# A change to a kernel

A Trainium2 kernel in raw Bass. Each change is traced through the code before it is run; then its result is given, and at the end why.

## The inputs

The reference program's inputs, by name, type and shape:

~~~text
L0_attn_x: float32 [8, 256, 128]
L0_attn_w_qkv: float32 [128, 384]
L0_attn_w_out: float32 [128, 128]
L0_attn_b_out: float32 [128]
L0_attn_void_q: float32 [1, 16, 1, 8]
L0_attn_void_k: float32 [1, 16, 1, 8]
L0_attn_void_v: float32 [1, 16, 1, 8]
L0_attn_attention_trace: float32 [16, 1, 1]
L0_attn_temperature_factor: float32 [16, 1, 1]
L0_ffn_Wqkv: float32 [6, 128, 3072]
L0_ffn_q_scale: float32 [6, 64]
L0_ffn_k_scale: float32 [6, 64]
L0_ffn_Wo: float32 [6, 1024, 128]
L0_ffn_ln_g: float32 [6, 128]
L0_ffn_ln_b: float32 [6, 128]
L0_ffn_W1: float32 [6, 128, 682]
L0_ffn_b1: float32 [6, 682]
L0_ffn_W2: float32 [6, 341, 128]
L0_ffn_b2: float32 [6, 128]
~~~

## The kernel

This version passes the check below. Parts that the changes do not touch are left out, as marked.

~~~python
from contextlib import ExitStack
import numpy as np
import concourse.bass as bass
from concourse import mybir
F32 = mybir.dt.float32
F32R = mybir.dt.float32r
BF16 = mybir.dt.bfloat16
ALU = mybir.AluOpType
ACT = mybir.ActivationFunctionType
AX_X = mybir.AxisListType.X
P = 128
B, N, D = 8, 256, 128
TT = N // P
TILES = B * TT
GH, GD = 16, 8
NK = N + 1
GU = TT * GH // 2
DEPTH, H, DH, WIN = 6, 16, 64, 32
INNER = H * DH
NG = 4
HG = H // NG
GC = HG * DH
PR = HG // 2
NW = P // WIN
ITERS = DEPTH * B
FI = int(D * 4 * 2 / 3)
FCH = [(0, 128), (128, 128), (256, FI - 256)]
QKV = 3 * INNER
PIECE = QKV // B
LN_PARTS = ((0, TT), (TT, TILES))
LN_EXP = "natural_log_exp_and_others"
NORM_G = 2.0 ** 10
NVEC = 9
# ... lines 34 to 41 left out
    scale = base[None, :] ** power[:, None]
    scale = np.concatenate([scale, scale], -1)
# ... lines 44 to 67 left out
def bass_dual_attention(nc: bass.Bass, A: dict, out: bass.AP):
    with ExitStack() as ctx:
        def sb(name, shape, dt=F32):
            return ctx.enter_context(nc.sbuf_tensor(name, shape, dt))
        PS = ctx.enter_context(nc.psum_tensor("PS", [P, 8, 512], F32))
# ... lines 73 to 94 left out
        w_raw = sb("w_raw", [P, 2 * QKV])
# ... lines 96 to 101 left out
        rinv = sb("rinv", [P, 2, TT * HG])
        ss = sb("ss", [P, 16])
        ssm = sb("ssm", [P, 2, 16])
        ssl = sb("ssl", [P, 2, 16])
        guess = sb("guess", [P, 2, 16])
# ... lines 107 to 121 left out
        def part(n):
            taken[0] += n
            return arena[:, taken[0] - n:taken[0]]
# ... lines 125 to 146 left out
        pr = part(1024).rearrange("p (u h t k) -> p u h t k", u=2, t=TT, h=HG)
# ... lines 148 to 151 left out
        wh_flat = wh[:, :, :, :].rearrange("p u a n -> p (u a n)")
        wl_flat = wl[:, :, :, :].rearrange("p u a n -> p (u a n)")
        names = """ld_x ld_const ld_gw ld_vec ld_raw ld_wo ld_w1 ld_w2 st_out
        vec_clear zeroed cleared ones_set mask_set temp_set spread_mm qscale_set voidk_set ln_step ln_guess g_bias ln_sq xn_t state_set rot_set
        g_k_mm g_k g_kz g_q_mm g_q g_x g_v_mm g_v g_s g_mx g_sub g_exp g_void g_pt g_pT g_o g_oT g_tok g_tokev g_num g_acc
        g_den g_att g_attT_mm g_attT g_y g_res
        split_hi split_lo xh_set xl_set s_qk s_v sq_set v_set ss_set ssm_set ssl_set guess_set nw1_set nw2_set nw3_set rn_set t1_set t2_set add_set qn_set
        tq_mm tk_mm qT_set kz_set s_mm mx_set sub_set exp_set sum_set inv_set pn_set pt_mm pT_set o_mm o_set
        f_y f_x1 f_xs2 f_mean f_xc f_sq f_var f_ve f_ln f_guess f_n1 f_n2 f_rs f_xr f_xn f_vec f_hg f_hgc f_gate f_h f_y2
        o_t o_add""".split()
        S = {n: ctx.enter_context(nc.semaphore(n)) for n in names}
        block = ctx.enter_context(nc.Block())
        def unit(i, g, back=0):
            return i + (g - back) // NG, (g - back) % NG
        def done(i, g, back=0):
            return i * NG + (g - back + 1)
        def live(i):
            return not isinstance(i, int) or 0 <= i < ITERS
        def layer_of(i):
            if isinstance(i, int):
                return i // B
            return nc.s_assert_within(i >> 3, 0, DEPTH - 1, skip_runtime_bounds_check_because="iterations end before ITERS")
        def wait(eng, name, value):
            if not isinstance(value, int) or value > 0:
                eng.wait_ge(S[name], value)
        def sweep(eng, body):
            for i in range(4):
                body(i)
            with eng.Fori(4, ITERS) as i:
                body(i)
            for i in range(ITERS, ITERS + 3):
                body(i)
        def gunit(b, c, back=0):
            return b + (c - back) // GU, (c - back) % GU
        def gdone(b, c, back=0):
            return b * GU + (c - back + 1)
        def glive(b):
            return not isinstance(b, int) or 0 <= b < B
        def gsweep(eng, body):
            body(0)
            body(1)
            with eng.Fori(2, B) as b:
                body(b)
            body(B)
        def state(rows, b, shift):
            return xT[rows, bass.ds(b * (N + 1) + 1 - shift, N)]
        lower, upper = slice(0, D // 2), slice(D // 2, D)
        @block.sync
        def _(sp):
# ... lines 201 to 214 left out
            vv_src = A["L0_attn_void_v"].rearrange("a h b d -> (a b) h d")
            sp.dma_start(voidv[:, :, 0:GD], vv_src.to_broadcast([P, GH, GD])).then_inc(S["ld_gw"], 16)
            sp.dma_start(bo, A["L0_attn_b_out"].rearrange("(a d) -> a d", a=1).to_broadcast([P, D])).then_inc(S["ld_gw"], 16)
            sp.dma_start(w_raw[:, 0:QKV], A["L0_ffn_Wqkv"][0]).then_inc(S["ld_raw"], 16)
            hd = DH // 2
            for k, name in enumerate(("L0_ffn_q_scale", "L0_ffn_k_scale")):
                a = A[name].rearrange("(o l) d -> o l d", o=1)
                c = k * DH
                sp.dma_start(gains[:, :, c:c + DH], a.to_broadcast([P, DEPTH, DH])).then_inc(S["ld_vec"], 16)
                sp.dma_start(gains_sw[:, :, c:c + hd], a[:, :, hd:DH].to_broadcast([P, DEPTH, hd])).then_inc(S["ld_vec"], 16)
                sp.dma_start(gains_sw[:, :, c + hd:c + DH], a[:, :, 0:hd].to_broadcast([P, DEPTH, hd])).then_inc(S["ld_vec"], 16)
            vv = vec_all[:, :].rearrange("p (l v) -> p l v", v=NVEC)
            sp.wait_ge(S["vec_clear"], 1)
            with nc.allow_non_contiguous_dma(reason="small vectors"):
                def column(n, k, src):
                    sp.dma_start(vv[0:n, :, k:k + 1], src.rearrange("l (p o) -> p l o", o=1)).then_inc(S["ld_vec"], 16)
                column(P, 0, A["L0_ffn_ln_g"])
                column(P, 1, A["L0_ffn_ln_b"])
                for c, (c0, cn) in enumerate(FCH):
                    for half in range(2):
                        column(cn, 2 + 3 * half + c, A["L0_ffn_b1"][:, half * FI + c0:half * FI + c0 + cn])
                column(P, 8, A["L0_ffn_b2"])
            def load_wo(l):
                sp.dma_start(wo[:, :, :], A["L0_ffn_Wo"][l].rearrange("(c p) n -> p c n", p=P)).then_inc(S["ld_wo"], 16)
            def load_w1(l):
                sp.dma_start(w1[:, :], A["L0_ffn_W1"][l]).then_inc(S["ld_w1"], 16)
            def load_w2(l):
                sp.dma_start(w2[:, 0:2, :], A["L0_ffn_W2"][l][0:2 * P, :].rearrange("(c p) n -> p c n", p=P)).then_inc(S["ld_w2"], 16)
                sp.dma_start(w2[0:FCH[2][1], 2, :], A["L0_ffn_W2"][l][2 * P:FI, :]).then_inc(S["ld_w2"], 16)
            load_wo(0)
            load_w1(0)
            load_w2(0)
            sp.wait_ge(S["ld_raw"], 16)
            sp.dma_start(w_raw[:, QKV:2 * QKV], A["L0_ffn_Wqkv"][1]).then_inc(S["ld_raw"], 16)
            for l in range(1, DEPTH):
                c = (l + 1) % 2 * QKV
                sp.wait_ge(S["ld_raw"], 16 * (l + 1))
                sp.wait_ge(S["split_lo"], B * l)
                sp.dma_start(w_raw[:, c:c + QKV], A["L0_ffn_Wqkv"][(l + 1) % DEPTH]).then_inc(S["ld_raw"], 16)
                sp.wait_ge(S["f_y"], B * l)
                load_wo(l)
# ... lines 256 to 265 left out
        def _(pool):
# ... lines 267 to 278 left out
            for u in range(2):
                last = pool.tensor_tensor(gkz3[:, u * GH:(u + 1) * GH, N], head_col[:, :],
                                          voidk[:, 0:1].to_broadcast([P, GH]), ALU.mult)
            last.then_inc(S["voidk_set"], 1)
            def spread_keys(b, h0):
                if h0 == 0:
                    pool.wait_ge(S["g_k"], b + 1)
                    wait(pool, "g_s", (b - 1) * GU)
                u = b & 1
                dst = gkz[:, bass.ds(u * (GH * NK) + h0 * NK, 4 * NK)].rearrange("p (h k) -> p h k", h=4)
                pool.tensor_tensor(
                    dst[:, :, 0:N], gk.unsqueeze(1).to_broadcast([P, 4, N]),
                    head_col[:, h0:h0 + 4].unsqueeze(2).to_broadcast([P, 4, N]), ALU.mult).then_inc(S["g_kz"], 1)
            for h0 in range(0, GH, 4):
                spread_keys(0, h0)
            def g_body(b, more=True):
                for c in range(GU):
                    j, cj = gunit(b, c, 1)
                    if glive(j):
                        pool.wait_ge(S["g_exp"], gdone(b, c, 1))
                        h0, t = cj // 2 * 2, cj % 2
                        wait(pool, "g_num", j - 1)
                        pool.tensor_copy(gpv[:, bass.ds((j & 1) * (TT * GH) + t * GH + h0, 2)], gp[:, cj % 4, :, N]).then_inc(S["g_void"], 1)
                    if 6 <= c < 10 and glive(b) and more:
                        spread_keys(b + 1, 4 * (c - 6))
            g_body(0)
            g_body(1)
            with pool.Fori(2, B - 1) as b:
                g_body(b)
            g_body(B - 1, more=False)
            g_body(B)
            pool.wait_ge(S["ld_vec"], 16 * 15)
            rot3 = rot[:, :].rearrange("p (l k t n) -> p l k t n", l=DEPTH, k=2, t=TT)
            for l in range(DEPTH):
                for k, gain in enumerate((gains, gains_sw)):
                    last = pool.tensor_tensor(rot3[:, l, k], rot_base[:, k, :, :],
                                              gain[:, l, :].unsqueeze(1).to_broadcast([P, TT, 2 * DH]), ALU.mult)
            last.then_inc(S["rot_set"], 1)
            pool.wait_ge(S["g_res"], B)
            pool.wait_ge(S["g_void"], GU * B)
            pool.memset(kz[:, :, :, :, :], 0.0)
            pool.memset(pT0[:, :, :], 0.0)
            pool.memset(pT1[:, :, :], 0.0).then_inc(S["cleared"], 1)
            def body(i):
                for g in range(NG):
                    j, gj = unit(i, g, 1)
                    if live(j):
                        k, n = gj % 2, done(i, g, 1)
                        pool.wait_ge(S["ssm_set"], n)
                        pool.wait_ge(S["guess_set"], n)
                        pool.tensor_tensor(newton[:, 0, :], guess[:, k, :], guess[:, k, :], ALU.mult).then_inc(S["nw1_set"], 1)
                        pool.wait_ge(S["nw1_set"], n)
                        pool.tensor_tensor(newton[:, 1, :], newton[:, 0, :], ssm[:, k, :], ALU.mult).then_inc(S["nw2_set"], 1)
                        pool.wait_ge(S["nw2_set"], n)
                        pool.tensor_tensor(newton[:, 2, :], newton[:, 1, :], one_half[:, :], ALU.add).then_inc(S["nw3_set"], 1)
                        pool.wait_ge(S["nw3_set"], n)
                        pool.tensor_tensor(rn[:, k, :], newton[:, 2, :], guess[:, k, :], ALU.mult).then_inc(S["rn_set"], 1)
                    j3, g3 = unit(i, g, 3)
                    if live(j3):
                        k = g3 % 2
                        p2 = pr[:, k].rearrange("p h t k -> p (h t) k")
                        pool.wait_ge(S["inv_set"], done(i, g, 3))
                        pool.tensor_tensor(p2, p2, rinv[:, k, :].unsqueeze(2).to_broadcast([P, TT * HG, 2 * WIN]),
                                           ALU.mult).then_inc(S["pn_set"], 1)
                    if live(j):
                        k = gj % 2
                        pool.wait_ge(S["add_set"], done(i, g, 1))
                        pool.wait_ge(S["rn_set"], done(i, g, 1))
                        wait(pool, "tk_mm", done(i, g, 3))
                        for q in range(2):
                            dst, src = (a[:, k, :].rearrange("p (t u n) -> p t u n", t=TT, u=2)[:, :, q].rearrange("p t (h d) -> p t h d", d=DH)
                                        for a in (qn, t1))
                            norm = rn[:, k, :].rearrange("p (t u h) -> p t u h", t=TT, u=2)[:, :, q].unsqueeze(3)
                            pool.tensor_tensor(dst, src, norm.to_broadcast([P, TT, HG, DH]), ALU.mult).then_inc(S["qn_set"], 1)
                    if g == 0 and live(i - 3):
                        f = i - 3
                        for c, (_, n) in enumerate(FCH):
                            pool.wait_ge(S["f_gate"], 3 * f + c + 1)
                            wait(pool, "f_y2", f)
                            pool.tensor_tensor(hT[0:n, c, :], hg[0:n, c, 0:N], hg[0:n, c, N:], ALU.mult).then_inc(S["f_h"], 1)
                    if live(i):
                        k = g % 2
                        pool.wait_ge(S["t2_set"], done(i, g))
                        pool.tensor_tensor(t1[:, k, :], t1[:, k, :], t2, ALU.add).then_inc(S["add_set"], 1)
                    if g == 2 and live(i):
                        c0 = (((i >> 3) + 1) & 1) * QKV + (i & 7) * PIECE
                        pool.wait_ge(S["split_hi"], i + B + 1)
                        pool.tensor_tensor(wl_flat[:, bass.ds(c0, PIECE)], w_raw[:, bass.ds(c0, PIECE)],
                                           wh_flat[:, bass.ds(c0, PIECE)].bitcast(F32), ALU.subtract).then_inc(S["split_lo"], 1)
            sweep(pool, body)
        @block.scalar
        def _(act):
            act.preload_act_table_set(LN_EXP)
            def take_state(b):
                act.wait_ge(S["xn_t"], b + 1)
                act.activation(xT[:, b * (N + 1) + 1:(b + 1) * (N + 1)], PS[:, b % 4, b // 4 * N:(b // 4 + 1) * N], ACT.Copy).then_inc(S["state_set"], 1)
            def take_keys(b):
                act.wait_ge(S["g_k_mm"], b + 1)
                wait(act, "g_kz", 4 * b)
                act.activation(gk, PS[:, 7, 0:N], ACT.Copy).then_inc(S["g_k"], 1)
            for n, (a0, a1) in enumerate(LN_PARTS):
                act.wait_ge(S["ln_step"], 9 * n + 3)
                act.activation(sq_tok[:, a0 * D:a1 * D], xc_tok[:, a0 * D:a1 * D], ACT.Square).then_inc(S["ln_sq"], 1)
                act.wait_ge(S["ln_step"], 9 * n + 5)
                act.activation(stat[:, 1, a0:a1], stat[:, 3, a0:a1], ACT.Ln).then_inc(S["ln_guess"], 1)
                act.wait_ge(S["ln_guess"], 2 * n + 1)
                act.activation(stat[:, 0, a0:a1], stat[:, 1, a0:a1], ACT.Exp, scale=-0.5).then_inc(S["ln_guess"], 1)
                act.wait_ge(S["zeroed"], 1)
                for b in range(a0 // TT, a1 // TT):
# ... lines 388 to 390 left out
            def g_body(b, more=True):
                for c in range(GU):
                    if glive(b) and c == 0:
                        act.wait_ge(S["g_q_mm"], b + 1)
                        act.wait_ge(S["qscale_set"], 1)
                        act.activation(gq, PS[:, 7, 0:N], ACT.Copy, scale=qscale[:, 0:1]).then_inc(S["g_q"], 1)
                        wait(act, "g_v_mm", b)
                        act.activation(xg, state(slice(0, P), b, 0), ACT.Copy).then_inc(S["g_x"], 1)
                    if glive(b) and c == 3:
                        act.wait_ge(S["g_v_mm"], b + 1)
                        wait(act, "g_o", b * GU)
                        if isinstance(b, int) and b == 0:
                            act.wait_ge(S["ones_set"], 1)
                        act.activation(gv[:, :, :, 0:GD], PS[:, 7, 0:N].rearrange("p (t h d) -> p t h d", t=TT, h=GH), ACT.Copy).then_inc(S["g_v"], 1)
                    j, cj = gunit(b, c, 1)
                    if glive(j):
                        act.wait_ge(S["g_sub"], gdone(b, c, 1))
                        act.activation(gp[:, cj % 4], gp[:, cj % 4], ACT.Exp).then_inc(S["g_exp"], 1)
                    j, cj = gunit(b, c, 2)
                    if glive(j):
                        act.wait_ge(S["g_pt"], gdone(b, c, 2))
                        wait(act, "g_o", gdone(b, c, 4))
                        act.activation(gpT[:, cj % 2], PS[:, 4, :], ACT.Copy).then_inc(S["g_pT"], 1)
                    j, cj = gunit(b, c, 3)
                    if glive(j) and cj % 4 == 3:
                        n = cj // 4
                        act.wait_ge(S["g_o"], gdone(b, c, 3))
                        wait(act, "g_tok", 4 * j + n - 1)
                        act.activation(goT[:, n % 2, :], PS[:, 5, 0:N], ACT.Copy).then_inc(S["g_oT"], 1)
                    if c == 10 and glive(b - 1):
                        act.wait_ge(S["g_attT_mm"], b)
                        act.activation(gattT, PS[:, 7, 0:N], ACT.Copy).then_inc(S["g_attT"], 1)
                    if c == 5 and glive(b) and more:
                        take_keys(b + 1)
                    if c == 13 and glive(b):
                        act.wait_ge(S["ld_raw"], 16)
                        act.activation(wh_flat[:, bass.ds(b * PIECE, PIECE)], w_raw[:, bass.ds(b * PIECE, PIECE)], ACT.Copy).then_inc(S["split_hi"], 1)
            g_body(0)
            g_body(1)
# ... lines 430 to 433 left out
            def lead_state(i):
                b = i & (B - 1)
                act.wait_ge(S["state_set"], i + 1)
                act.activation(xh[lower, :], state(lower, b, 0), ACT.Copy)
                act.activation(xh[upper, :], state(upper, b, 1), ACT.Copy).then_inc(S["xh_set"], 1)
            lead_state(0)
            act.wait_ge(S["cleared"], 1)
            def body(i):
                for g in range(NG):
                    if live(i):
                        wait(act, "ss_set", done(i, g, 1))
                        for t in range(TT):
                            act.wait_ge(S["s_qk"], TT * (done(i, g) - 1) + t + 1)
                            act.activation(sq[:, t * 512:(t + 1) * 512], PS[:, t, :], ACT.Square).then_inc(S["sq_set"], 1)
                    j, gj = unit(i, g, 3)
                    if live(j):
                        k = gj % 2
                        act.wait_ge(S["sub_set"], done(i, g, 3))
                        act.activation(pr[:, k].rearrange("p h t k -> p (h t k)"), pr[:, k].rearrange("p h t k -> p (h t k)"),
                                       ACT.Exp).then_inc(S["exp_set"], 1)
                    j, gj = unit(i, g, 4)
                    if live(j):
                        act.wait_ge(S["o_mm"], done(i, g, 4))
                        if gj == 0:
                            wait(act, "f_y", j - 1)
                        dst = oT[:, bass.ds(j & 1, 1), 2 * gj:2 * gj + 2, :].rearrange("p u c n -> p (u c n)")
                        act.activation(dst, PS[:, 2, :], ACT.Copy).then_inc(S["o_set"], 1)
                    j, gj = unit(i, g, 2)
                    if live(j):
                        k = gj % 2
                        act.wait_ge(S["tq_mm"], done(i, g, 2))
                        wait(act, "s_mm", done(i, g, 4))
                        act.activation(qT[:, k].rearrange("p a n -> p (a n)"), PS[:, 3, :], ACT.Copy).then_inc(S["qT_set"], 1)
                        act.wait_ge(S["tk_mm"], done(i, g, 2))
                        kt = PS[:, 4, :].rearrange("p (a n) -> p a n", a=PR)
                        act.activation(kz[0:DH, k, :, 0, WIN:], kt[0:DH], ACT.Copy)
                        act.activation(kz[DH:P, k, :, 1, WIN:], kt[DH:P], ACT.Copy).then_inc(S["kz_set"], 1)
                    if live(i):
                        act.wait_ge(S["s_v"], done(i, g))
                        wait(act, "o_mm", done(i, g, 4))
                        act.activation(v[:, g].rearrange("p t n -> p (t n)"), PS[:, 2, :], ACT.Copy).then_inc(S["v_set"], 1)
                    if g == 1 and live(i - 2):
                        act.wait_ge(S["f_ve"], i - 1)
                        act.activation(rs[:, :], var[:, :], ACT.Ln).then_inc(S["f_ln"], 1)
                        act.wait_ge(S["f_ln"], i - 1)
                        act.activation(rs[:, :], rs[:, :], ACT.Exp, scale=-0.5).then_inc(S["f_guess"], 1)
                    if g == 3 and live(i) and (not isinstance(i, int) or i + 1 < ITERS):
                        act.wait_ge(S["s_v"], done(i, 3))
                        lead_state(i + 1)
                    if g == 0 and live(i - 2):
                        act.wait_ge(S["f_xc"], i - 1)
                        act.activation(xc2, xc, ACT.Square).then_inc(S["f_sq"], 1)
                    if g == 3 and live(i - 2):
                        for c, (_, n) in enumerate(FCH):
                            act.wait_ge(S["f_hgc"], 3 * (i - 2) + c + 1)
                            act.activation(hg[0:n, c, N:], hg[0:n, c, N:], ACT.Gelu, bias=vec[0:n, 5 + c:6 + c]).then_inc(S["f_gate"], 1)
                        act.preload_act_table_set(LN_EXP)
                    j, gj = unit(i, g, 3)
                    if live(j):
                        act.wait_ge(S["pt_mm"], done(i, g, 3))
                        wait(act, "o_mm", done(i, g, 4))
                        src = PS[:, 6, :].rearrange("p (h n) -> p h n", h=HG)
                        for t in range(TT):
                            dst = (pT0, pT1)[t]
                            for w in range(NW):
                                k0, s0, q0 = (w - 1) * WIN, t * 2 * WIN, w * WIN
                                if w == 0:
                                    moves = [(s0 + WIN, WIN, dst, 0, 0)] + [(s0, WIN, pT0, P - WIN, P)] * t
                                elif k0 % (2 * WIN) == 0:
                                    moves = [(s0, 2 * WIN, dst, k0, q0)]
                                else:
                                    moves = [(s0, WIN, dst, k0, q0), (s0 + WIN, WIN, dst, k0 + WIN, q0)]
                                for r, n, to, d0, c0 in moves:
                                    last = act.activation(to[d0:d0 + n, :, c0:c0 + WIN], src[r:r + n, :, q0:q0 + WIN], ACT.Copy)
                        last.then_inc(S["pT_set"], 1)
                    if live(i):
                        act.wait_ge(S["ssm_set"], done(i, g))
                        act.activation(ssl[:, g % 2, :], ssm[:, g % 2, :], ACT.Ln, scale=-2.0).then_inc(S["ssl_set"], 1)
                        act.wait_ge(S["ssl_set"], done(i, g))
                        wait(act, "rn_set", done(i, g, 2))
                        act.activation(guess[:, g % 2, :], ssl[:, g % 2, :], ACT.Exp, scale=-0.5).then_inc(S["guess_set"], 1)
                    if g == 1 and live(i):
                        c0 = (((i >> 3) + 1) & 1) * QKV + (i & 7) * PIECE
                        act.wait_ge(S["ld_raw"], 16 * ((i >> 3) + 2))
                        act.activation(wh_flat[:, bass.ds(c0, PIECE)], w_raw[:, bass.ds(c0, PIECE)], ACT.Copy).then_inc(S["split_hi"], 1)
            sweep(act, body)
        @block.vector
        def _(dve):
            dve.wait_ge(S["ld_gw"], 16 * 7)
            dve.tensor_scalar(temp[:, 3:4], temp[:, 0:1], -1.0, None, ALU.mult).then_inc(S["temp_set"], 1)
            dve.wait_ge(S["temp_set"], 1)
            dve.tensor_tensor(temp[:, 2:3], temp[:, 0:1], temp[:, 3:4], ALU.max).then_inc(S["temp_set"], 1)
            dve.wait_ge(S["temp_set"], 2)
            dve.tensor_tensor(temp[:, 3:4], temp[:, 2:3], temp[:, 1:2], ALU.mult).then_inc(S["temp_set"], 1)
            dve.wait_ge(S["temp_set"], 3)
            dve.tensor_scalar(temp[:, 4:5], temp[:, 3:4], 1.0, 1.0, ALU.add, ALU.max).then_inc(S["temp_set"], 1)
            dve.wait_ge(S["temp_set"], 4)
            dve.reciprocal(temp[:, 5:6], temp[:, 4:5]).then_inc(S["temp_set"], 1)
            x3 = x_tok[:, :].rearrange("p (a d) -> p a d", d=D)
            xc3 = xc_tok.rearrange("p (a d) -> p a d", d=D)
            for n, (a0, a1) in enumerate(LN_PARTS):
                tiles = slice(a0, a1)
                x, xc_part, shape = x3[:, tiles], xc3[:, tiles], [P, a1 - a0, D]
                dve.wait_ge(S["ld_x"], 16 * (n + 1))
                dve.tensor_reduce(stat[:, 0, tiles], x, AX_X, ALU.add).then_inc(S["ln_step"], 1)
                dve.wait_ge(S["ln_step"], 9 * n + 1)
                dve.tensor_scalar(stat[:, 1, tiles], stat[:, 0, tiles], 1.0 / D, None, ALU.mult).then_inc(S["ln_step"], 1)
                dve.wait_ge(S["ln_step"], 9 * n + 2)
                dve.tensor_tensor(xc_part, x, stat[:, 1, tiles].unsqueeze(2).to_broadcast(shape), ALU.subtract).then_inc(S["ln_step"], 1)
                dve.wait_ge(S["ln_sq"], n + 1)
                dve.tensor_reduce(stat[:, 2, tiles], sq_tok[:, a0 * D:a1 * D].rearrange("p (a d) -> p a d", d=D), AX_X, ALU.add).then_inc(S["ln_step"], 1)
                dve.wait_ge(S["ln_step"], 9 * n + 4)
                dve.tensor_scalar(stat[:, 3, tiles], stat[:, 2, tiles], 1.0 / D, 1e-5, ALU.mult, ALU.add).then_inc(S["ln_step"], 1)
                dve.wait_ge(S["ln_guess"], 2 * (n + 1))
                dve.scalar_tensor_tensor(out=stat[:, 1, tiles], in0=stat[:, 0, tiles], scalar=-0.5, in1=stat[:, 0, tiles], op0=ALU.mult, op1=ALU.mult).then_inc(S["ln_step"], 1)
                dve.wait_ge(S["ln_step"], 9 * n + 6)
                dve.tensor_tensor(stat[:, 2, tiles], stat[:, 1, tiles], stat[:, 3, tiles], ALU.mult).then_inc(S["ln_step"], 1)
                dve.wait_ge(S["ln_step"], 9 * n + 7)
                dve.scalar_tensor_tensor(out=stat[:, 1, tiles], in0=stat[:, 2, tiles], scalar=1.5, in1=stat[:, 0, tiles], op0=ALU.add, op1=ALU.mult).then_inc(S["ln_step"], 1)
                dve.wait_ge(S["ln_step"], 9 * n + 8)
                dve.tensor_tensor(xc_part, xc_part, stat[:, 1, tiles].unsqueeze(2).to_broadcast(shape), ALU.mult).then_inc(S["ln_step"], 1)
                if n == 0:
                    dve.wait_ge(S["spread_mm"], 1)
                    dve.tensor_scalar(qscale[:, :], PS[:, 6, 0:1], float(D) ** -0.5, None, ALU.mult).then_inc(S["qscale_set"], 1)
            dve.wait_ge(S["ld_const"], 16 * 5)
            dve.tensor_copy(ident_bf[:, :], ident[:, :])
            dve.tensor_copy(mask_bf[:, :], mask_f).then_inc(S["mask_set"], 1)
            def g_body(b):
                for c in range(GU):
                    if glive(b):
# ... lines 564 to 570 left out
                        dve.tensor_tensor(gp[:, c % 4], PS[:, bank:bank + 2, 0:NK],
                                          gmx[:, c % 2, :].unsqueeze(2).to_broadcast([P, 2, NK]), ALU.subtract).then_inc(S["g_sub"], 1)
                    j, cj = gunit(b, c, 6)
                    if glive(j) and cj % 4 == 3:
# ... lines 575 to 581 left out
                    if c == 5 and glive(f):
                        dve.wait_ge(S["g_void"], b * GU)
                        void = gpv[:, bass.ds((f & 1) * (TT * GH), TT * GH)]
                        dve.tensor_tensor(
                            gacc.rearrange("p (t h) d -> p t h d", t=TT),
                            void.rearrange("p (t h) -> p t h", t=TT).unsqueeze(3).to_broadcast([P, TT, GH, GD + 1]),
                            voidv[:, :, :].unsqueeze(1).to_broadcast([P, TT, GH, GD + 1]), ALU.mult).then_inc(S["g_num"], 1)
                    if c == 6 and glive(f):
                        dve.wait_ge(S["g_num"], b)
# ... lines 591 to 595 left out
                    if c == 8 and glive(f):
                        dve.wait_ge(S["g_den"], b)
                        wait(dve, "g_attT_mm", b - 1)
                        dve.tensor_tensor(gatt[:, :, :].rearrange("p t (h d) -> p (t h) d", h=GH), gacc[:, :, 0:GD],
                                          gden[:, :].unsqueeze(2).to_broadcast([P, TT * GH, GD]), ALU.mult).then_inc(S["g_att"], 1)
                    if c == 12 and glive(f):
                        rows = x_tok[:, bass.ds((b - 1) * (TT * D), TT * D)]
                        dve.wait_ge(S["g_bias"], b)
                        dve.wait_ge(S["g_y"], b)
                        dve.tensor_tensor(rows, rows, PS[:, 7, 0:N], ALU.add).then_inc(S["g_res"], 1)
                    if c == 13 and glive(b):
                        rows = x_tok[:, bass.ds(b * (TT * D), TT * D)].rearrange("p (t d) -> p t d", t=TT)
                        dve.tensor_tensor(rows, rows, bo.unsqueeze(1).to_broadcast([P, TT, D]), ALU.add).then_inc(S["g_bias"], 1)
                    if c == 14 and glive(b):
                        dve.wait_ge(S["split_hi"], b + 1)
                        dve.tensor_tensor(wl_flat[:, bass.ds(b * PIECE, PIECE)], w_raw[:, bass.ds(b * PIECE, PIECE)],
                                          wh_flat[:, bass.ds(b * PIECE, PIECE)].bitcast(F32), ALU.subtract).then_inc(S["split_lo"], 1)
            gsweep(dve, g_body)
            def trail_state(i):
                b = i & (B - 1)
                dve.wait_ge(S["xh_set"], i + 1)
                dve.tensor_tensor(xl[lower, :], state(lower, b, 0), xh[lower, :].bitcast(F32), ALU.subtract)
                dve.tensor_tensor(xl[upper, :], state(upper, b, 1), xh[upper, :].bitcast(F32), ALU.subtract).then_inc(S["xl_set"], 1)
            trail_state(0)
            dve.wait_ge(S["rot_set"], 1)
            ROT = TT * 2 * DH
            def inverse_deviations(f):
                dve.wait_ge(S["f_guess"], f + 1)
                wait(dve, "f_hg", 3 * f)
                dve.scalar_tensor_tensor(out=xn[:, :], in0=rs[:, :], scalar=-0.5, in1=rs[:, :], op0=ALU.mult, op1=ALU.mult).then_inc(S["f_n1"], 1)
                dve.wait_ge(S["f_n1"], f + 1)
                dve.tensor_tensor(var[:, :], xn[:, :], var[:, :], ALU.mult).then_inc(S["f_n2"], 1)
                dve.wait_ge(S["f_n2"], f + 1)
                dve.scalar_tensor_tensor(out=rs[:, :], in0=var[:, :], scalar=1.5, in1=rs[:, :], op0=ALU.add, op1=ALU.mult).then_inc(S["f_rs"], 1)
            def normalise(f):
                dve.wait_ge(S["f_rs"], f + 1)
                dve.tensor_tensor(var[:, :], xc, rs[:, :], ALU.mult).then_inc(S["f_xr"], 1)
                dve.wait_ge(S["f_xr"], f + 1)
                dve.wait_ge(S["f_vec"], f + 1)
                dve.tensor_scalar(xn[:, :], var[:, :], vec[:, 0:1], vec[:, 1:2], ALU.mult, ALU.add).then_inc(S["f_xn"], 1)
            def take_hidden(f, c):
                n = FCH[c][1]
                dve.wait_ge(S["f_hg"], 3 * f + c + 1)
                wait(dve, "f_h", 3 * f)
                dve.tensor_scalar(hg[0:n, c, 0:N], PS[0:n, 7, 0:N], vec[0:n, 2 + c:3 + c], None, ALU.add)
                dve.tensor_copy(hg[0:n, c, N:], PS[0:n, 7, N:]).then_inc(S["f_hgc"], 1)
            def body(i):
                for g in range(NG):
# ... lines 644 to 646 left out
                    if g == 2 and live(i - 3):
                        f = i - 3
                        dve.wait_ge(S["f_y2"], f + 1)
                        new = xT[:, bass.ds((f & 7) * (N + 1) + 1, N)]
                        dve.scalar_tensor_tensor(out=new, in0=PS[:, 7, 0:N], scalar=vec[:, 8:9], in1=x1[:, bass.ds(f & 1, 1)].squeeze(1),
                                                 op0=ALU.add, op1=ALU.add).then_inc(S["state_set"], 1)
                    if g == 2 and live(i - 2):
                        if live(i - 3):
                            dve.wait_ge(S["state_set"], B + i - 2)
                            dve.wait_ge(S["f_gate"], 3 * (i - 2))
                        dve.tensor_copy(vec[:, :], vec_all[:, bass.ds(layer_of(i - 2) * NVEC, NVEC)]).then_inc(S["f_vec"], 1)
                        normalise(i - 2)
                    if g == 3 and live(i - 2):
                        take_hidden(i - 2, 1)
                    if g == 0 and live(i - 2):
                        f = i - 2
                        dve.wait_ge(S["f_y"], f + 1)
                        dve.wait_ge(S["state_set"], B - 1 + f)
                        own = bass.ds(f & 1, 1)
                        dve.tensor_tensor(x1[:, own].squeeze(1), PS[:, 7, N:2 * N],
                                          xT[:, bass.ds((f & 7) * (N + 1) + 1, N)], ALU.add).then_inc(S["f_x1"], 1)
                        dve.wait_ge(S["f_x1"], f + 1)
                        wait(dve, "f_xc", f)
                        dve.tensor_scalar(xs2[lower, :], x1[lower, own].squeeze(1), 1.0, None, ALU.mult)
                        dve.tensor_scalar(xs2[upper, 1:], x1[upper, own, 0:N - 1].squeeze(1), 1.0, None, ALU.mult).then_inc(S["f_xs2"], 1)
                    k = g % 2
                    if live(i):
                        wait(dve, "qn_set", 2 * done(i, g, 2))
                        qk4 = PS[:, 0:2, :].rearrange("p t (q h d) -> p (t q) h d", q=2, h=HG)
                        layer = layer_of(i)
                        cos = rot[:, bass.ds(layer * (2 * ROT), ROT)].rearrange("p (u d) -> p u d", d=DH)
                        sin = rot[:, bass.ds(layer * (2 * ROT) + ROT, ROT)].rearrange("p (u d) -> p u d", d=DH)
                        t4 = t1[:, k].rearrange("p (u h d) -> p u h d", u=4, h=HG)
                        for t in range(TT):
                            dve.wait_ge(S["sq_set"], TT * (done(i, g) - 1) + t + 1)
                            u2 = slice(2 * t, 2 * t + 2)
                            last = dve.tensor_tensor(t4[:, u2], qk4[:, u2], cos[:, u2].unsqueeze(2).to_broadcast([P, 2, HG, DH]), ALU.mult)
                        last.then_inc(S["t1_set"], 1)
                    j, gj = unit(i, g, 3)
                    if live(j):
                        kj = gj % 2
                        dve.wait_ge(S["exp_set"], done(i, g, 3))
                        dve.tensor_reduce(rsum[:, kj, :], pr[:, kj].rearrange("p h t k -> p (h t) k"), AX_X, ALU.add).then_inc(S["sum_set"], 1)
                        dve.wait_ge(S["sum_set"], done(i, g, 3))
                        dve.reciprocal(rinv[:, kj, :], rsum[:, kj, :]).then_inc(S["inv_set"], 1)
                    if live(i):
                        hd = DH // 2
                        wait(dve, "add_set", done(i, g, 1))
                        o4 = t2.rearrange("p (u h d) -> p u h d", u=4, h=HG)
                        for lo, hi in ((0, hd), (hd, 0)):
                            last = dve.tensor_tensor(o4[:, :, :, lo:lo + hd], qk4[:, :, :, hi:hi + hd],
                                                     sin[:, :, lo:lo + hd].unsqueeze(2).to_broadcast([P, 4, HG, hd]), ALU.mult)
                        last.then_inc(S["t2_set"], 1)
                    if g == 3 and live(i - 2):
                        take_hidden(i - 2, 2)
                    if g == 2 and live(i - 2):
                        take_hidden(i - 2, 0)
                    if g == 0 and live(i - 2):
                        dve.wait_ge(S["f_mean"], i - 1)
                        dve.wait_ge(S["f_xs2"], i - 1)
                        dve.tensor_tensor(xc, xs2[:, :], PS[:, 7, 0:N], ALU.subtract).then_inc(S["f_xc"], 1)
                    if live(i):
                        dve.tensor_reduce(ss[:, :], sq.rearrange("p (u d) -> p u d", d=DH), AX_X, ALU.add).then_inc(S["ss_set"], 1)
                        dve.wait_ge(S["ss_set"], done(i, g))
                        wait(dve, "nw2_set", done(i, g, 2))
                        dve.tensor_scalar(ssm[:, k, :], ss[:, :], 1e-24, -0.5 * NORM_G ** 2, ALU.max, ALU.mult).then_inc(S["ssm_set"], 1)
                    if g == 3 and live(i) and (not isinstance(i, int) or i + 1 < ITERS):
                        trail_state(i + 1)
                    j, gj = unit(i, g, 2)
                    if live(j):
                        k = gj % 2
                        s3 = PS[:, 5, :].rearrange("p (u k) -> p u k", k=2 * WIN)
                        dve.wait_ge(S["s_mm"], done(i, g, 2))
                        dve.tensor_reduce(rmx[:, k, :], s3, AX_X, ALU.max).then_inc(S["mx_set"], 1)
                        dve.wait_ge(S["mx_set"], done(i, g, 2))
                        wait(dve, "pt_mm", done(i, g, 4))
                        dve.tensor_tensor(pr[:, k].rearrange("p h t k -> p (h t) k"), s3,
                                          rmx[:, k, :].unsqueeze(2).to_broadcast([P, TT * HG, 2 * WIN]), ALU.subtract).then_inc(S["sub_set"], 1)
                    if g == 1 and live(i - 2):
                        inverse_deviations(i - 2)
            sweep(dve, body)
            for q in range(4):
                dve.wait_ge(S["o_t"], q + 1)
                rows = x_tok[:, 4 * q * D:4 * (q + 1) * D]
                dve.tensor_tensor(rows, rows, PS[:, q, :], ALU.add).then_inc(S["o_add"], 1)
        @block.tensor
        def _(pe):
            pe.wait_ge(S["ld_const"], 16 * 5)
            pe.wait_ge(S["temp_set"], 5)
            pe.matmul(PS[:, 6, 0:1], spread[:, :], temp[:, 5:6], start=True, stop=True).then_inc(S["spread_mm"], 1)
            misc = PS[:, 7, 0:N]
            def g_keys(b):
                pe.matmul(misc, wg[:, D:2 * D], state(slice(0, P), b, 0), start=True, stop=True).then_inc(S["g_k_mm"], 1)
            for n, (a0, a1) in enumerate(LN_PARTS):
                pe.wait_ge(S["ln_step"], 9 * (n + 1))
                for b in range(a0 // TT, a1 // TT):
                    wait(pe, "state_set", b - 3)
                    for t in range(TT):
                        c, c0 = (b * TT + t) * D, b // 4 * N + t * P
                        last = pe.transpose(PS[:, b % 4, c0:c0 + P], xc_tok[:, c:c + D], ident[:, :])
                    last.then_inc(S["xn_t"], 1)
                if n == 0:
# ... lines 749 to 753 left out
            def g_body(b, more=True):
                for c in range(GU):
# ... lines 756 to 761 left out
                    if glive(b):
# ... lines 763 to 765 left out
                        for e in range(2):
                            h = c // 2 * 2 + e
                            keys = gkz[:, bass.ds((b & 1) * (GH * NK) + h * NK, NK)]
                            t = c % 2
                            last = pe.matmul(PS[:, 2 * (c % 2) + e, 0:NK], gq[:, t * P:(t + 1) * P], keys, start=True, stop=True)
# ... lines 771 to 834 left out
            def body(i):
                for g in range(NG):
                    if live(i):
# ... lines 838 to 846 left out
                        for t in range(TT):
                            for n, (x, w) in enumerate(parts):
                                last = pe.matmul(PS[:, t, :], x[:, t * P:(t + 1) * P], w[:, bass.ds(u, 1), 0:2, g * GC:(g + 1) * GC].squeeze(1),
                                                 start=(n == 0), stop=(n == 2))
                            last.then_inc(S["s_qk"], 1)
                    j, gj = unit(i, g, 4)
                    if live(j):
                        pe.wait_ge(S["pT_set"], done(i, g, 4))
                        ju, _ = unit(i, g, 1)
                        if live(ju):
                            pe.wait_ge(S["v_set"], done(i, g, 1))
                        wait(pe, "o_set", done(i, g, 5))
                        for a in range(PR):
                            for t, q0, probs in ((0, 0, pT0), (1, P, pT1)):
                                for e in range(2):
                                    h = 2 * a + e
                                    n = probs.shape[2]
                                    last = pe.matmul(PS[e * DH:(e + 1) * DH, 2, a * N + q0:a * N + q0 + n],
                                                     v[:, gj, t, h * DH:(h + 1) * DH], probs[:, h, :],
                                                     start=(t == 0), stop=(t == 1), skip_group_check=True)
                        last.then_inc(S["o_mm"], 1)
                    j, gj = unit(i, g, 2)
                    if live(j):
                        k = gj % 2
                        for q, (free, mm) in enumerate((("qT_set", "tq_mm"), ("kz_set", "tk_mm"))):
                            pe.wait_ge(S["qn_set"], 2 * done(i, g, 2) - 1 + q)
# ... lines 873 to 920 left out
                    if live(j):
                        k = gj % 2
                        pe.wait_ge(S["pn_set"], done(i, g, 3))
                        wait(pe, "pT_set", done(i, g, 4))
                        for h in range(HG):
# ... lines 926 to 940 left out
            def hidden(f, c):
                c0, n = FCH[c]
                pe.wait_ge(S["f_xn"], f + 1)
                pe.wait_ge(S["ld_w1"], 16 * ((f >> 3) + 1))
                wait(pe, "f_hgc", 3 * f + c)
                for half in range(2):
                    w0 = half * FI + c0
                    last = pe.matmul(PS[0:n, 7, half * N:(half + 1) * N], w1[:, w0:w0 + n], xn[:, :], start=True, stop=True)
                last.then_inc(S["f_hg"], 1)
# ... lines 950 to 957 left out
_INS = ["L0_attn_x", "L0_attn_w_qkv", "L0_attn_w_out", "L0_attn_b_out", "L0_attn_void_q", "L0_attn_void_k",
        "L0_attn_void_v", "L0_attn_attention_trace", "L0_attn_temperature_factor", "L0_ffn_Wqkv", "L0_ffn_q_scale",
        "L0_ffn_k_scale", "L0_ffn_Wo", "L0_ffn_ln_g", "L0_ffn_ln_b", "L0_ffn_W1", "L0_ffn_b1", "L0_ffn_W2", "L0_ffn_b2"]
def kernel(**inputs):
# ... lines 962 to 967 left out
    for name, a in given.items():
        arrays[f"in_{name}"] = a
        aps[name] = nc.dram_tensor(f"in_{name}", a.shape, mybir.dt.from_np(a.dtype), kind="ExternalInput").ap()
    result = nc.dram_tensor("result", (B, N, D), F32, kind="ExternalOutput").ap()
# ... lines 972 to 975 left out
~~~

## The check

Each version is built for the chip and then run in the instruction-level simulator with its race detector on. The run must end, and the outputs must be finite and agree with the reference within bounds. A version can fail by a data race, a semaphore race, a deadlock, NaN or inf, wrong values, a read of memory that it has not written, or a refusal by the build. The simulator fills memory that was never written with NaN and refuses most reads of bytes that still belong to an earlier tile.

## Change 1, to the kernel above

~~~diff
--- before.py
+++ after.py
@@ -321,6 +321,13 @@
             pool.memset(pT1[:, :, :], 0.0).then_inc(S["cleared"], 1)
             def body(i):
                 for g in range(NG):
+                    j, gj = unit(i, g, 3)
+                    if live(j):
+                        k = gj % 2
+                        p2 = pr[:, k].rearrange("p h t k -> p (h t) k")
+                        pool.wait_ge(S["inv_set"], done(i, g, 3))
+                        pool.tensor_tensor(p2, p2, rinv[:, k, :].unsqueeze(2).to_broadcast([P, TT * HG, 2 * WIN]),
+                                           ALU.mult).then_inc(S["pn_set"], 1)
                     j, gj = unit(i, g, 1)
                     if live(j):
                         k, n = gj % 2, done(i, g, 1)
@@ -333,13 +340,6 @@
                         pool.tensor_tensor(newton[:, 2, :], newton[:, 1, :], one_half[:, :], ALU.add).then_inc(S["nw3_set"], 1)
                         pool.wait_ge(S["nw3_set"], n)
                         pool.tensor_tensor(rn[:, k, :], newton[:, 2, :], guess[:, k, :], ALU.mult).then_inc(S["rn_set"], 1)
-                    j3, g3 = unit(i, g, 3)
-                    if live(j3):
-                        k = g3 % 2
-                        p2 = pr[:, k].rearrange("p h t k -> p (h t) k")
-                        pool.wait_ge(S["inv_set"], done(i, g, 3))
-                        pool.tensor_tensor(p2, p2, rinv[:, k, :].unsqueeze(2).to_broadcast([P, TT * HG, 2 * WIN]),
-                                           ALU.mult).then_inc(S["pn_set"], 1)
                     if live(j):
                         k = gj % 2
                         pool.wait_ge(S["add_set"], done(i, g, 1))
@@ -472,6 +472,18 @@
                         act.wait_ge(S["s_v"], done(i, g))
                         wait(act, "o_mm", done(i, g, 4))
                         act.activation(v[:, g].rearrange("p t n -> p (t n)"), PS[:, 2, :], ACT.Copy).then_inc(S["v_set"], 1)
+                    j, gj = unit(i, g, 1)
+                    if live(j):
+                        k, n = gj % 2, done(i, g, 1)
+                        act.wait_ge(S["ssm_set"], n)
+                        act.activation(ssl[:, k, :], ssm[:, k, :], ACT.Ln, scale=-2.0).then_inc(S["ssl_set"], 1)
+                        act.wait_ge(S["ssl_set"], n)
+                        wait(act, "rn_set", done(i, g, 3))
+                        act.activation(guess[:, k, :], ssl[:, k, :], ACT.Exp, scale=-0.5).then_inc(S["guess_set"], 1)
+                    if g == 1 and live(i):
+                        c0 = (((i >> 3) + 1) & 1) * QKV + (i & 7) * PIECE
+                        act.wait_ge(S["ld_raw"], 16 * ((i >> 3) + 2))
+                        act.activation(wh_flat[:, bass.ds(c0, PIECE)], w_raw[:, bass.ds(c0, PIECE)], ACT.Copy).then_inc(S["split_hi"], 1)
                     if g == 1 and live(i - 2):
                         act.wait_ge(S["f_ve"], i - 1)
                         act.activation(rs[:, :], var[:, :], ACT.Ln).then_inc(S["f_ln"], 1)
@@ -506,16 +518,6 @@
                                 for r, n, to, d0, c0 in moves:
                                     last = act.activation(to[d0:d0 + n, :, c0:c0 + WIN], src[r:r + n, :, q0:q0 + WIN], ACT.Copy)
                         last.then_inc(S["pT_set"], 1)
-                    if live(i):
-                        act.wait_ge(S["ssm_set"], done(i, g))
-                        act.activation(ssl[:, g % 2, :], ssm[:, g % 2, :], ACT.Ln, scale=-2.0).then_inc(S["ssl_set"], 1)
-                        act.wait_ge(S["ssl_set"], done(i, g))
-                        wait(act, "rn_set", done(i, g, 2))
-                        act.activation(guess[:, g % 2, :], ssl[:, g % 2, :], ACT.Exp, scale=-0.5).then_inc(S["guess_set"], 1)
-                    if g == 1 and live(i):
-                        c0 = (((i >> 3) + 1) & 1) * QKV + (i & 7) * PIECE
-                        act.wait_ge(S["ld_raw"], 16 * ((i >> 3) + 2))
-                        act.activation(wh_flat[:, bass.ds(c0, PIECE)], w_raw[:, bass.ds(c0, PIECE)], ACT.Copy).then_inc(S["split_hi"], 1)
             sweep(act, body)
         @block.vector
         def _(dve):
@@ -706,6 +708,7 @@
                         dve.wait_ge(S["f_xs2"], i - 1)
                         dve.tensor_tensor(xc, xs2[:, :], PS[:, 7, 0:N], ALU.subtract).then_inc(S["f_xc"], 1)
                     if live(i):
+                        wait(dve, "ssm_set", done(i, g, 1))
                         dve.tensor_reduce(ss[:, :], sq.rearrange("p (u d) -> p u d", d=DH), AX_X, ALU.add).then_inc(S["ss_set"], 1)
                         dve.wait_ge(S["ss_set"], done(i, g))
                         wait(dve, "nw2_set", done(i, g, 2))
~~~

### Trace

1. The diff, hunk by hunk.
- Hunks 1 and 2 (pool): the `p2 * rinv` block (`pr`, `rinv`, waits `inv_set`, increments `pn_set`, back 3) moves ahead of the Newton block; `j3, g3` become `j, gj`.
- Hunks 3 and 4 (act): the Ln/Exp block (`ssm`, `ssl`, `guess`; `ssm_set`, `ssl_set`, `rn_set`, `guess_set`) moves up behind the `v_set` copy and now works one unit behind. The weight copy (`w_raw` to `wh_flat`; `ld_raw`, `split_hi`) moves with it, text unchanged.
- Hunk 5 (dve): `wait(dve, "ssm_set", done(i, g, 1))` is added before the reduce into `ss`.

2. Numbering. Step s = 4i + g gives `done(i, g, back)` = s − back + 1, and unit u's increment brings its semaphore to u + 1. ITERS = 48, so units run 0 to 191 and steps 0 to 203. NG = 4 is even, so slot k = u % 2.

3. Names in the pool body. Does reusing `j, gj` corrupt the later `qn_set` block? `j, gj = unit(i, g, 1)` follows the moved block and reassigns both, so `live(j)` and `k = gj % 2` still mean unit s − 1. In act, the next user starts with `j, gj = unit(i, g, 3)`; the Gelu and move loops rebind `n` and `c0` before use.

4. Counts of the guess block. Step 0: j = −1, skipped. Step 1: unit 0, k = 0, n = 1, `rn_set` value −1, skipped by `wait`. Step 3: unit 2, k = 0, n = 3, `rn_set` ≥ 1. Step 100: unit 99, k = 1, n = 100, `rn_set` ≥ 98. Step 192: j = 47, gj = 3, unit 191, n = 192, `rn_set` ≥ 190. Step 193: j = 48, dead. All 192 units are covered once. For unit u the old wait was `rn_set` ≥ u − 1, and s − 2 with s = u + 1 is again u − 1: unit u − 2, the last pool reader of `guess[:, k]`, has completed. Pool's `guess_set` ≥ n = s matches unit s − 1.

5. Overwriting `ssm[:, k]`. DVE writes unit u after `wait(dve, "nw2_set", done(i, g, 2))`, value u − 1. That increment follows pool's `guess_set` ≥ u − 1, which follows act's `ssl_set` ≥ u − 1, the completion of the Ln that read `ssm` for unit u − 2. Both readers are finished. `ssl[:, k]` is rewritten after `rn_set` ≥ u − 3 only, but the Ln of unit u also waits `ssm_set` ≥ u + 1, which lies behind `nw2_set` ≥ u − 1 and so behind the Exp that read `ssl` for unit u − 2. Ordered.

6. A lost side effect. Before the change, act waited `ssm_set` ≥ s + 1 at the end of step s. That wait is now `ssm_set` ≥ s, in the middle of step s. Act's accesses between the old point and the new point lose that order:
- Square into `sq` at step s + 1: `wait(act, "ss_set", done(i, g, 1))` covers the reduce of step s that read `sq`.
- `ss` rewritten by the reduce of step s + 1 while the `tensor_scalar` of step s reads it: formerly ordered through act's wait and `sq_set`; the added line waits `ssm_set` ≥ s + 1 directly. At step 0 the value is 0 and is skipped. DVE itself made that increment earlier, so the wait is satisfiable.
- Exp on `pr[:, k]`: own wait on `sub_set`.
- `oT` copy from bank 2: `o_mm`, `f_y`; DVE's printed lines do not touch bank 2 in the sweep.
- `qT` and `kz` copies from banks 3 and 4, `v` copy from bank 2: waits on PE semaphores; no printed DVE access to them in the sweep.
- Banks 0 and 1: DVE reads `qk4` only after `sq_set` for each t, and act's Square of step s + 1 comes after `ss_set` ≥ s + 1. That reduce was issued after both `qk4` readers. The Square also waits `s_qk` for the new unit; PE's waits before it (lines 838 to 846) are left out.

7. Accesses that now come later in act's knowledge. After the new point in step s, act has `ssm_set` ≥ s, the same value it held throughout step s before the change. The `f_ln`, `lead_state`, `f_sq`, Gelu and `pT_set` blocks therefore keep their order against DVE.

8. The weight copy. At i = 0, c0 = 3072 and `ld_raw` ≥ 32; at i = 8, c0 = 0 and `ld_raw` ≥ 48; at i = 47, c0 = 7·384 = 2688 and `ld_raw` ≥ 112. It overwrites the half that the previous layer used. At i = 8, step 33, act has already waited `s_v` ≥ 34, past the projections of unit 31. Pool's last read of piece c0 was 16 iterations earlier (DVE's in `g_body` for the first round), and `ld_raw` ≥ 48 lies behind `sp.wait_ge(S["split_lo"], B * l)` with value 8. For i = 16, `ld_raw` ≥ 64 lies behind `split_lo` ≥ 16, covering the reads of i = 0 to 7. Pool still waits `split_hi` ≥ i + 9; one increment per iteration, unchanged.

9. Cycles. Act's guess in step s needs DVE's `ssm` of step s − 1 and pool's `rn` of step s − 2, both from earlier steps. Pool step s needs `guess_set` ≥ s, now produced in act step s after the `v_set` copy. What does act need before that point, among other things?
- `s_qk` of step s: PE's first block.
- `sub_set` ≥ s − 2: DVE step s − 1.
- `o_mm` ≥ s − 3: PE step s, needing `pT_set` ≥ s − 3 and `v_set` ≥ s, both from act step s − 1.
- `tq_mm`, `tk_mm` ≥ s − 1: PE step s, needing `qn_set` up to 2(s − 1), from pool step s − 1, which needs the guess of act step s − 1.
- `s_v` ≥ s + 1: PE lines 873 to 920 are left out. Act already waited for this at the same place.

None of the printed conditions needs pool step s.

10. The tighter loop. Act's later wait `pt_mm` ≥ s − 2 needs PE's `pn_set` ≥ s − 2 from pool step s. The moved `pn` block needs only `inv_set` ≥ s − 2, from DVE step s, which before that point needs `qn_set` ≥ 2(s − 1), `sq_set`, and `exp_set` ≥ s − 2, all from pool step s − 1 or the head of act step s. DVE's earlier `take_hidden(i - 2, 1)` waits `f_hg` and `f_h` ≥ 3f, pool's g = 0 block of the same i, and `f_gate` ≥ 3(i − 2), act's step at i − 1. DVE step s + 1 needs pool's `qn` of step s, which needs `tk_mm` ≥ s − 2 and the mid-step guess, and the guess needs nothing from DVE step s + 1. DVE's `add_set` ≥ s and `nw2_set` ≥ s − 1 come from pool step s − 1. The chain runs strictly backwards.

11. Data of the moved `pn` block. `inv_set` ≥ s − 2 follows `sum_set` and `exp_set`, so `pr[:, k]` and `rinv[:, k]` are written and DVE's read is done. `rinv[:, k]` is rewritten two steps on, after `exp_set`, `sub_set` and `wait(dve, "pt_mm", done(i, g, 4))`, which lies behind `pn_set`. It shares no buffer with the Newton block.

12. Tables and operands. The operands are unchanged. Ln and Exp now precede the Gelu of g = 3, with `LN_EXP` loaded at the start and again after each Gelu, so the right set is active.

13. Weighing. No printed line shows an unordered access, a changed count or a cycle. The riskiest access is the reduce rewriting `ss`, closed by the added `ssm_set` wait. The residual risk is a cycle or lost order through the omitted PE and DVE lines. The version should pass.

Verdict before the run: it passes the check (chance of passing: 85 in 100).

### Result

The version passed the check.

## Why change 1 passed

A near version failed with a data race:

~~~text
RaceCondition: Single-core race (core 0)
WRITE(ss) without proper synchronization with prior op READ(ss) which is DVE instruction #378, but this WRITE is only synchronized with DVE instructions through #377.
Prior Instruction I-3038 : DVE TensorScalarPtr wait:S[ss_set]>=1 out=[dt.float32@ssm_set:[[32, 128], [1, 16]]] in=[dt.float32@ss_set:[[16, 128], [1, 16]], 0.000000000000000000000001, -524288] op0=AluOpType.max reverse0=False op1=AluOpType.mult reverse1=False apply_transpose=False is_tensor_scalar_addr=False is_scalar_tensor_tensor=False is_tensor_tensor_scan=False negate_second_output=False  update:S[ssm_set]++1
[cut]
~~~

From that version to this one:

~~~diff
--- before.py
+++ after.py
@@ -709,4 +709,5 @@
                         dve.tensor_tensor(xc, xs2[:, :], PS[:, 7, 0:N], ALU.subtract).then_inc(S["f_xc"], 1)
                     if live(i):
+                        wait(dve, "ssm_set", done(i, g, 1))
                         dve.tensor_reduce(ss[:, :], sq.rearrange("p (u d) -> p u d", d=DH), AX_X, ALU.add).then_inc(S["ss_set"], 1)
                         dve.wait_ge(S["ss_set"], done(i, g))
~~~

The change could most easily have broken at `ss`, a single buffer that DVE rewrites every step with `dve.tensor_reduce(ss[:, :], ...)` and reads with `dve.tensor_scalar(ssm[:, k, :], ss[:, :], ...)`. In the original kernel act closed each step with `act.wait_ge(S["ssm_set"], done(i, g))`. Its next Square came after that wait, and DVE waited `sq_set` before the next reduce, so the read of `ss` had completed. Moving the guess block one unit back leaves act with no wait on that read before the next Square. The added `wait(dve, "ssm_set", done(i, g, 1))` restores the order directly: at step 1 it asks for value 1, the increment of the read at step 0.

The near version lacks only that line. Its message names a WRITE(ss) not synchronized with the prior READ(ss), I-3038, the `tensor_scalar` with `wait:S[ss_set]>=1` and scalar -524288 (-0.5 times 2^20), so unit 0. The write is not printed; the only printed writer of `ss` is the reduce, likely that of step 1.

The deciding rule comes from the message: queue order on DVE does not count as synchronization, a semaphore does. The Trainium skill, "VectorE: DVE Perf Modes", reports the same-engine hazard only for a read after a write, and says one intervening DVE op removed it, so harm on the chip without the line is not shown.

The trace in hindsight. The forecast was right. Step 6 decided it: it found the lost `ssm_set` wait and the line that replaces it for `ss`. Step 5 miscounts one value: act's last `rn_set` wait before the Ln of unit u is the one for unit u − 1, which is `rn_set` ≥ u − 2, not u − 3; the order through `ssm_set` that the step then gives holds. Step 8 is false on "16 iterations earlier (DVE's in `g_body` for the first round)": only i = 8 to 15 overwrite pieces whose subtract into `wl_flat` ran in `g_body`; i = 0 to 7 (c0 = 3072 to 5760) have no printed earlier reader. Step 10 gives the `f_gate` wait to `take_hidden`, but it stands in DVE's g = 2 block before the copy into `vec`. Its "The chain runs strictly backwards" does not hold step by step: DVE step s waits `sq_set` and `exp_set` from act step s, and pool's `inv_set` comes from DVE step s; the chain is acyclic. Steps 6, 8 and 9 rested on left-out PE lines; the pass settles those doubts for the simulator.

To carry over. When a wait on one engine is moved or shifted back a unit, list the buffers of other engines that it ordered indirectly, including a single-slot buffer that one engine rewrites after its own read. Check that a semaphore still links that read's completion to the next write.
